# A change to a kernel

A Trainium2 kernel in raw Bass. Each change is traced through the code before it is run; then its result is given, and at the end why.

## The inputs

From the reference program:

~~~python
kernel_name = 'mk_prb_d1_jaxref_r4_e43d69'
_drawn_inputs = setup_inputs
def setup_inputs(seed: int=0):
    np.random.seed(seed)
    _w = jnp.asarray
    def _L0_attn_setup():
        import jax, jax.numpy as jnp
        import numpy as np
        import math
        D_MODEL = 256
        NUM_HEADS = 16
        D_HEAD = D_MODEL // NUM_HEADS
        N_FREQ = D_HEAD // 2 + 1
        COMPRESSION_RATIO = 0.5
        def _spectral_filter(t, mask):
            tf = jnp.fft.rfft(t, axis=-1)
            tf = tf * mask
            return jnp.fft.irfft(tf, n=t.shape[-1], axis=-1).astype(t.dtype)
        key = jax.random.key(seed)
        k_x, k_qkv, k_out, k_b, k_m = jax.random.split(key, 5)
        B, S = (2, 512)
        x = jax.random.normal(k_x, (B, S, D_MODEL), dtype=jnp.float32)
        w_qkv = jax.random.normal(k_qkv, (D_MODEL, 3 * D_MODEL), dtype=jnp.float32) / math.sqrt(D_MODEL)
        w_out = jax.random.normal(k_out, (D_MODEL, D_MODEL), dtype=jnp.float32) / math.sqrt(D_MODEL)
        b_out = jax.random.normal(k_b, (D_MODEL,), dtype=jnp.float32) * 0.01
        init_logit = math.log(COMPRESSION_RATIO / (1.0 - COMPRESSION_RATIO))
        mask_logits = init_logit + 0.1 * jax.random.normal(k_m, (N_FREQ,), dtype=jnp.float32)
        return {'x': x, 'w_qkv': w_qkv, 'w_out': w_out, 'b_out': b_out, 'mask_logits': mask_logits}
    _L0_attn_in = _L0_attn_setup()
    def _L0_ffn_setup():
        import jax, jax.numpy as jnp
        import numpy as np
        import math
        BETA = 0.9
        THRESHOLD = 1.0
        NUM_STEPS = 5
        ALPHA = 2.0
        @jax.custom_vjp
        def spike_fn(u):
            return (u > 0).astype(u.dtype)
        def _spike_fwd(u):
            return (spike_fn(u), u)
        def _spike_bwd(u, g):
            s = jnp.pi / 2.0 * ALPHA * u
            return (g * (ALPHA / 2.0) / (1.0 + s * s),)
        spike_fn.defvjp(_spike_fwd, _spike_bwd)
        key = jax.random.key(seed)
        k1, k2, k3 = jax.random.split(key, 3)
        n_embd = 256
        x = jax.random.normal(k1, (4, 512, n_embd), dtype=jnp.float32)
        W_fc = jax.random.normal(k2, (4 * n_embd, n_embd), dtype=jnp.float32) / math.sqrt(n_embd)
        W_proj = jax.random.normal(k3, (n_embd, 4 * n_embd), dtype=jnp.float32) / math.sqrt(4 * n_embd)
        return {'x': x, 'W_fc': W_fc, 'W_proj': W_proj}
    _L0_ffn_in = _L0_ffn_setup()
    _d = {'L0_attn_x': _L0_attn_in['x'], 'L0_attn_w_qkv': _L0_attn_in['w_qkv'], 'L0_attn_w_out': _L0_attn_in['w_out'], 'L0_attn_b_out': _L0_attn_in['b_out'], 'L0_attn_mask_logits': _L0_attn_in['mask_logits'], 'L0_ffn_W_fc': _L0_ffn_in['W_fc'], 'L0_ffn_W_proj': _L0_ffn_in['W_proj']}
    _x0 = _d['L0_attn_x']
    _d['L0_attn_x'] = jax.random.normal(jax.random.fold_in(jax.random.key(seed), 1), (2, 2048, 256), dtype=_x0.dtype)
    del _x0
    return _d
def setup_inputs(seed=0):
    import zlib
    import numpy as np
    out = dict(_drawn_inputs(seed))
    spreads = {}
    factors = {'L0_attn_b_out': 7.009, 'L0_attn_mask_logits': 35.705}
    for name, (base, spread) in spreads.items():
        noise = np.random.default_rng([zlib.crc32(name.encode()), seed]).standard_normal(out[name].shape)
        drawn = base * np.exp(spread * noise) if base else spread * noise
        out[name] = jnp.asarray(drawn.astype(out[name].dtype))
    for name, factor in factors.items():
        out[name] = (out[name] * factor).astype(out[name].dtype)
    return out
~~~

## The kernel

This version passes the check below. Parts that the changes do not touch are left out, as marked.

~~~python
from contextlib import ExitStack
import numpy as np
import concourse.bass as bass
from concourse import mybir
P = 128
B, S, D = 2, 2048, 256
H, DH = 16, 16
F = 4 * D
NF = DH // 2 + 1
TOK = B * S
KC = D // P
NT = TOK // P
TB = S // P
BLK = 512
NB = TOK // BLK
KT = BLK // P
QB = 2 * H * DH // P
FC = F // P
HALF = S // 2
ROWS = 4 * DH + 2
UNITS = 2 * TB
STEPS = 2 * TB
LEAD = 8
FIRST_MAX = 2 * (UNITS - LEAD)
LAG = 2
FIRST = 6
PS = 4
QK_BANKS = 2
AHEAD = [0, 4, 8, 8]
USES = 5
STACK = 6 * 16
SIDE = 4 * DH
SPIKES = 5
BETA = 0.9
EPS = 1e-5
SCALE = float(DH) ** -0.5
# ... lines 37 to 39 left out
ALU = mybir.AluOpType
ACT = mybir.ActivationFunctionType
AX = mybir.AxisListType.X
def build(nc, x, wqk, wv, wout, bout, logits, wfc, wproj, basis, eye, out):
    with ExitStack() as ctx:
        def sb(name, shape, dt=F32):
            return ctx.enter_context(nc.sbuf_tensor(name, shape, dt))
        def sem(name):
            return ctx.enter_context(nc.semaphore(name))
        qk_dram = nc.dram_tensor("qk_scratch", [2, H, 2, DH, TOK], F32, kind="Internal").ap()
        zero_dram = nc.dram_tensor("zero_scratch", [2, S], F32, kind="Internal").ap()
        xnT = sb("xnT", [P, KC, TOK])
        v_all = sb("v_all", [P, NT, D])
        attn = sb("attn", [P, NT, D])
        counts = sb("counts", [P, NT, D], BF16)
        qst = [sb(f"qst{i}", [ROWS, S], F32R) for i in range(2)]
        kst = [sb(f"kst{i}", [ROWS, S], F32R) for i in range(2)]
        qup = sb("qup", [P, S], F32R)
        kup = [sb(f"kup{i}", [P, HALF], F32R) for i in range(2)]
        probs = sb("probs", [P, PS, HALF])
# ... lines 60 to 62 left out
        wout_sb = sb("wout_sb", [P, KC, D])
        bout_sb = sb("bout_sb", [P, D])
        ident = sb("ident", [P, P])
        relu_sb = sb("relu_sb", [P, FC, P])
        hid_sb = sb("hid_sb", [P, FC, P])
        y_sb = sb("y_sb", [P, D])
        lif = sb("lif", [P, 7, D])
        o_sb = sb("o_sb", [P, 2, TB // 2, 32])
        pmax = sb("pmax", [P, TB, 4])
        nmax = sb("nmax", [P, 8])
        shift = sb("shift", [P, 16])
        shiftT = sb("shiftT", [16, P])
        rden = sb("rden", [P, TB // 2])
        stats = sb("stats", [P, KT, 6])
        meanvar = sb("meanvar", [P, KT, 2])
        rstd = sb("rstd", [P, 5, KT])
        carrier = sb("carrier", [P, 2])
        filt = sb("filt", [P, 3, NF])
        x_in = attn[:, 0:2 * KT, :].rearrange("p (b k) d -> p b k d", b=2)
        x_norm = attn[:, 2 * KT:4 * KT, :].rearrange("p (b k) d -> p b k d", b=2)
        xb = probs[:, 0:2, :].rearrange("p b (c t) -> p b c t", c=KC)
        hilo = [t.rearrange("p (c t) -> p c t", c=2) for t in
                (probs[:, 2, :], probs[:, 3, :], relu_sb[:, :, :].rearrange("p f t -> p (f t)"),
                 hid_sb[:, :, :].rearrange("p f t -> p (f t)"))]
        early = counts[:, :, :].bitcast(F32).rearrange("p a b -> p (a b)")
        basis_sb = early[:, 0:NF * P].rearrange("p (f e) -> p f e", f=NF)
# ... lines 89 to 92 left out
        at += KC * QB * P
        wv_sb = early[:, at:at + KC * D].rearrange("p (c e) -> p c e", c=KC)
        at += KC * D
        filter_sb = early[:, at:at + P]
        assert at + 2 * P <= NT * D // 2
        filter_acc = [filter_sb, early[:, at + P:at + 2 * P]]
        x_end = [t[:, :, :].rearrange("p f t -> p (f t)").rearrange("p (k d) -> p k d", k=KT)
                 for t in (relu_sb, hid_sb)]
        attn_end = v_all[:, 0:2 * KT, :].rearrange("p (b k) d -> p b k d", b=2)
        attnT_end = v_all[:, 2 * KT:4 * KT, :].rearrange("p (b k) d -> p b (k d)", b=2)
        out_end = v_all[:, 4 * KT:6 * KT, :].rearrange("p (b k) d -> p b k d", b=2)
        ring = ctx.enter_context(nc.psum_tensor("ring", [P, 3, HALF], F32))
        banks = ctx.enter_context(nc.psum_tensor("banks", [P, 2, BLK], F32))
        po, misc = banks[:, 0, :], banks[:, 1, :]
        even_slot, max_slot, odd_slot = (ring[:, k, :] for k in range(3))
        end_slot = [even_slot, odd_slot]
        def score_slot(g):
            return ring[:, (4 * (g // 2) + g % 2) % 3, :]
        def unit_slot(g):
            return ring[:, (4 * (g // 2) + 2 + g % 2) % 3, :]
        mx = max_slot.rearrange("p (c e) -> p c e", c=2)
        proj_end = [max_slot.rearrange("p (k d) -> p k d", k=KT),
                    banks[:, :, :].rearrange("p b (c d) -> p (b c) d", c=2)]
        ident_in = sem("ident_in")
        logits_in = sem("logits_in")
        const_in = sem("const_in")
        late_in = sem("late_in")
        preset = sem("preset")
        zero_out = sem("zero_out")
# ... lines 122 to 150 left out
        pv_done = sem("pv_done")
        vst_ready = sem("vst_ready")
        po_taken = sem("po_taken")
        misc_full = sem("misc_full")
        misc_taken = sem("misc_taken")
        den_ready = sem("den_ready")
        normalised = sem("normalised")
        squared = sem("squared")
        lif_step = sem("lif_step")
        lif_done = sem("lif_done")
        end_x = [sem(f"end_x{i}") for i in range(2)]
        end_staged = sem("end_staged")
        end_spikes = sem("end_spikes")
        end_tr = sem("end_tr")
        end_trT = sem("end_trT")
        end_proj = sem("end_proj")
        end_base = sem("end_base")
        end_sum = sem("end_sum")
        end_out = [sem(f"end_out{i}") for i in range(2)]
        x_blocks = x.rearrange("b (n k p) d -> (b n) p k d", k=KT, p=P)
        out_blocks = out.rearrange("b (n k p) d -> (b n) p k d", k=KT, p=P)
        def use(i, k):
            return USES * i + 3 + k
        SHIFT_1, DOWN, SHIFT_0, UP_A, UP_B = range(USES)
        shift_out = misc[0:16, 3 * P:4 * P]
        def qk_psum(w):
            return banks[:, w % QK_BANKS, :]
        block = ctx.enter_context(nc.Block())
        @block.sync
        def _(sp):
            def load_x(t, p):
                sp.dma_start(x_in[:, p], x_blocks[t]).then_inc(x_landed[p], 16)
            load_x(0, 0)
            sp.dma_start(filt[:, 0, :], logits.partition_broadcast(P)).then_inc(logits_in, 16)
            sp.dma_start(ident[:], eye).then_inc(ident_in, 16)
            sp.dma_start(basis_sb, basis).then_inc(const_in, 16)
            sp.dma_start(wqk_raw, wqk).then_inc(const_in, 16)
# ... lines 188 to 194 left out
            def store_block(t):
                for w in range(QB):
                    g = w % 2
                    sp.wait_ge(lo_done, QB * t + w + 1 + QK_BANKS)
                    for part in range(2):
                        dst = qk_dram[w // 2, g * 8:(g + 1) * 8, part, :, bass.ds(t * BLK, BLK)]
                        sp.dma_start(dst, hilo[w][:, part, :]).then_inc(stored[w], 16)
            def load_stack(h, b):
                tok = slice(b * S, (b + 1) * S)
                for part in range(2):
                    for dup in range(2):
                        r = (2 * part + dup) * DH
                        sp.dma_start(qst[b][r:r + DH, :].bitcast(F32), qk_dram[0, h, part, :, tok]).then_inc(stack_in[b], 16)
                for dup in range(2):
                    r = dup * 2 * DH
                    src = qk_dram[1, h, :, :, tok].rearrange("r d t -> (r d) t")
                    sp.dma_start(kst[b][r:r + 2 * DH, :].bitcast(F32), src).then_inc(stack_in[b], 16)
            def load_upper_keys(h, b):
                for dup in range(2):
                    r = SIDE + dup * 2 * DH
                    src = qk_dram[1, h, :, :, b * S:(b + 1) * S].rearrange("r d (u c e) -> (r d) u c e", u=2, c=2)
                    sp.dma_start(kup[b][r:r + 2 * DH, :].rearrange("p (u e) -> p u e", u=2).bitcast(F32),
                                 src[:, :, 1, :]).then_inc(kup_in[b], 16)
            def load_upper_queries(h, b, half):
                cols = slice(half * HALF, (half + 1) * HALF)
                for part in range(2):
                    for dup in range(2):
                        r = SIDE + (2 * part + dup) * DH
                        src = qk_dram[0, h, part, :, b * S + half * HALF:b * S + (half + 1) * HALF]
                        sp.dma_start(qup[r:r + DH, cols].bitcast(F32), src).then_inc(qup_in[half], 16)
            def store_shift(n, b, half):
                sp.wait_ge(misc_taken, n[1] + 1)
                for r in range(2):
                    dst = qst[b][4 * DH + r:4 * DH + r + 1, half * HALF:(half + 1) * HALF]
                    sp.dma_start(dst.bitcast(F32), shiftT[8 * r:8 * r + 8, :]).then_inc(shift_in, 16)
            def next_x(t, p):
                sp.wait_ge(ln_done, t + 1)
                load_x(t + 2, p)
            with sp.Fori(0, NB // 4) as n:
                for p in range(2):
                    next_x(2 * n + p, p)
                    store_block(2 * n + p)
            for t in range(NB // 2, NB):
# ... lines 238 to 248 left out
                if t == NB // 2:
                    sp.dma_start(wfc_sb[:], wfc.rearrange("(c p) e -> p c e", p=P)).then_inc(late_in, 16)
                if t == NB // 2 + 1:
                    sp.dma_start(wproj_sb[:], wproj.rearrange("(c p) e -> p c e", p=P)).then_inc(late_in, 16)
                if t == NB // 2 + 2:
                    sp.dma_start(wout_sb[:], wout.rearrange("(c p) e -> p c e", p=P)).then_inc(late_in, 16)
                    sp.dma_start(bout_sb[:], bout.partition_broadcast(P)).then_inc(late_in, 16)
            store_shift((0, 0), 0, 0)
            for w in range(QB):
                sp.wait_ge(stored[w], 32 * (NB + 1))
            def head(h, b, last=False):
                i = 2 * h + b
                if not last:
                    sp.wait_ge(exp_done, STEPS * i + 2)
                    load_stack(h + b, 1 - b)
                    load_upper_keys(h + b, 1 - b)
                    load_upper_queries(h + b, 1 - b, 0)
                store_shift((None, use(i, SHIFT_1)), b, 1)
                if not last:
                    sp.wait_ge(mx_ready, FIRST_MAX + STEPS * i + LEAD)
                    load_upper_queries(h + b, 1 - b, 1)
                    store_shift((None, use(i, SHIFT_0)), 1 - b, 0)
            for h in range(H - 1):
                for b in range(B):
                    head(h, b)
            head(H - 1, 0)
            head(H - 1, 1, last=True)
            def end_load(t, p):
                sp.dma_start(x_end[p], x_blocks[t]).then_inc(end_x[p], 16)
            sp.wait_ge(misc_full, use(NT - 1, DOWN) + 1)
            end_load(0, 0)
            end_load(1, 1)
            def end_store(t, p):
                sp.wait_ge(end_sum, t + 3)
                sp.dma_start(out_blocks[t], out_end[:, p]).then_inc(end_out[p], 16)
            with sp.Fori(0, NB // 2 - 1) as n:
                for p in range(2):
                    t = 2 * n + p
                    sp.wait_ge(end_spikes, t + 1)
                    end_load(t + 2, p)
                    end_store(t, p)
            for t in range(NB - 2, NB):
                end_store(t, t % 2)
            for p in range(2):
                sp.wait_ge(end_out[p], 16 * (NB // 2 + 1))
        @block.gpsimd
        def _(pool):
            pool.memset(probs[0:1, 3, :], 0.0).then_inc(preset, 1)
            pool.wait_ge(preset, 1)
            pool.memset(lif[:, 4, :], 0.0).then_inc(preset, 1)
            for i in range(2):
# ... lines 300 to 307 left out
            pool.sem_inc(lo_done, QK_BANKS)
            pool.sem_inc(mx_taken, 2)
            pool.sem_inc(exp_done, 2)
            pool.sem_inc(pv_done, PS)
            for w in range(QB):
                pool.sem_inc(stored[w], 32)
            for s in range(2):
                pool.sem_inc(end_out[s], 16)
            pool.sem_inc(squared, 2)
            for free in (v_taken, lif_done):
                pool.sem_inc(free, 1)
            for free in (end_tr, end_trT, end_proj, end_sum):
                pool.sem_inc(free, 2)
            with pool.Fori(0, NB // 2) as n:
                for p in range(2):
                    t = 2 * n + p
                    pool.wait_ge(xb_ready, t + 1)
                    pool.tensor_copy(xnT[:, :, bass.ds(t * BLK, BLK)], xb[:, p]).then_inc(xnt_copied, 1)
            def stage_v(h, b, after):
                pool.wait_ge(pv_done, after)
                pool.tensor_copy(vst[b][:, :, 0:DH],
                                 v_all[:, b * TB:(b + 1) * TB, bass.ds(h * DH, DH)]).then_inc(vst_ready, 1)
            pool.wait_ge(v_taken, NB + 1)
            stage_v(0, 0, PS)
            mem, decayed, upd, acc, zeros, *spks = (lif[:, k, :] for k in range(7))
            LIF_LINKS = 4 * (SPIKES - 1) + 2
            def square(tile, part, k):
                c = slice(part * FC // 2, (part + 1) * FC // 2)
                pool.wait_ge(misc_taken, use(tile - 1, k) + 1)
                pool.tensor_tensor(hid_sb[:, c], relu_sb[:, c], relu_sb[:, c], ALU.mult).then_inc(squared, 1)
            square(0, 0, UP_A)
            def head(h, b, last=False):
                i = 2 * h + b
                if not last:
                    stage_v(h + b, 1 - b, STEPS * i + PS)
                square(i, 1, UP_B)
                n = LIF_LINKS * i
                pool.wait_ge(misc_taken, use(i, DOWN) + 1)
                pool.tensor_tensor(acc, zeros, zeros, ALU.add)
                pool.tensor_scalar(spks[0], y_sb[:], 1.0, None, ALU.is_gt)
                pool.tensor_scalar(decayed, y_sb[:], BETA, None, ALU.mult).then_inc(lif_step, 1)
                for step in range(1, SPIKES):
                    pool.wait_ge(lif_step, n + 1)
                    pool.tensor_tensor(upd, decayed, y_sb[:], ALU.add).then_inc(lif_step, 1)
                    pool.wait_ge(lif_step, n + 2)
                    pool.tensor_tensor(mem, upd, spks[(step + 1) % 2], ALU.subtract).then_inc(lif_step, 1)
                    pool.wait_ge(lif_step, n + 3)
                    pool.tensor_tensor(acc, acc, spks[(step + 1) % 2], ALU.add).then_inc(lif_step, 1)
                    pool.tensor_scalar(spks[step % 2], mem, 1.0, None, ALU.is_gt)
                    pool.tensor_scalar(decayed, mem, BETA, None, ALU.mult).then_inc(lif_step, 1)
                    n += 4
                pool.wait_ge(lif_step, n + 1)
                pool.tensor_tensor(acc, acc, spks[(SPIKES - 1) % 2], ALU.add).then_inc(lif_step, 1)
                pool.wait_ge(lif_step, n + 2)
                pool.tensor_tensor(carrier[:, 1:2], zeros[:, 0:1], zeros[:, 0:1], ALU.add)
                pool.tensor_copy(counts[:, bass.ds(i, 1), :].rearrange("p a d -> p (a d)"), acc).then_inc(lif_done, 1)
                if not last:
                    square(i + 1, 0, UP_A)
# ... lines 366 to 371 left out
        def _(act):
            act.wait_ge(logits_in, 16)
            act.activation(filt[:, 1, :], filt[:, 0, :], ACT.Exp, scale=-1.0).then_inc(filt_act, 1)
            def deviation(t):
                act.wait_ge(var_ready, t + 1)
                act.activation(rstd[:, 1, :], rstd[:, 0, :], ACT.Sqrt).then_inc(std_ready, 1)
            def take_transposed(t, p):
                act.wait_ge(tr_done, t + 1 + 2)
                act.wait_ge(xnt_copied, t + 1)
                act.activation(xb[:, p], even_slot.rearrange("p (c e) -> p c e", c=KC),
                               ACT.Copy).then_inc(xb_ready, 1)
            def take_high(t):
                for w in range(QB):
                    act.wait_ge(qk_ready, QB * t + w + 1)
                    act.wait_ge(stored[w], 32 * (t + 1))
                    act.activation(hilo[w][:, 0, :].bitcast(F32R), qk_psum(w), ACT.Copy).then_inc(hi_ready, 1)
            def take_v(t):
                act.wait_ge(v_ready, t + 1)
                act.activation(v_all[:, bass.ds(t * KT, KT), :], odd_slot.rearrange("p (k d) -> p k d", k=KT),
                               ACT.Copy).then_inc(v_taken, 1)
            def take_shift(u, landed):
                act.wait_ge(misc_full, u + 1)
                act.wait_ge(shift_in, 32 * landed)
                act.activation(shiftT[:, :].bitcast(F32R), shift_out, ACT.Copy).then_inc(misc_taken, 1)
# ... lines 396 to 417 left out
            def exponentials(g, s):
                act.wait_ge(score_ready, g + 1)
                act.wait_ge(pv_done, g + 1)
                act.activation(probs[:, s % PS, :], score_slot(g), ACT.Exp, scale=SCALE).then_inc(exp_done, 1)
# ... lines 422 to 426 left out
            def head(h, b, last=False):
                i = 2 * h + b
                for s in range(FIRST, STEPS + FIRST):
                    if s == 10:
                        take_up(i, 1, UP_B)
                    if s == 12:
                        take_shift(use(i, SHIFT_1), 2 * i + 1)
                    if s == 26:
                        act.wait_ge(misc_full, use(i, DOWN) + 1)
                        act.wait_ge(lif_done, i + 1)
                        act.activation(y_sb[:], misc[:, 0:D], ACT.Copy).then_inc(misc_taken, 1)
                    if s == 28 and not last:
                        take_shift(use(i, SHIFT_0), 2 * i + 2)
                    if s == 34 and not last:
                        take_up(i + 1, 0, UP_A)
                    if s < STEPS or not last:
                        exponentials(STEPS * i + s, s)
# ... lines 444 to 449 left out
                exponentials(s, s)
            for h in range(H - 1):
                for b in range(B):
                    head(h, b)
            head(H - 1, 0)
            head(H - 1, 1, last=True)
            with act.Fori(0, NB // 2) as n:
                for p in range(2):
                    t = 2 * n + p
                    act.wait_ge(end_tr, t + 3)
                    act.wait_ge(end_proj, t + 1)
                    act.activation(attnT_end[:, p], end_slot[p], ACT.Copy).then_inc(end_trT, 1)
        @block.tensor
        def _(pe):
            def transpose_block(t, p):
                pe.wait_ge(ln_done, t + 1)
                for c in range(KC):
                    for k in range(KT):
                        mm = pe.transpose(even_slot[:, c * BLK + k * P:c * BLK + (k + 1) * P],
                                          x_norm[:, p, k, c * P:(c + 1) * P], ident[:])
                mm.then_inc(tr_done, 1)
            def fold_filter():
                pe.wait_ge(const_in, 48)
                pe.wait_ge(filt_dve, NF + 2)
                for w in range(QB):
                    for c in range(KC):
                        mm = pe.matmul(odd_slot[:, c * BLK + w * P:c * BLK + (w + 1) * P],
                                       wqk_raw[:, w, c * P:(c + 1) * P], filter_acc[(NF - 1) % 2],
                                       start=True, stop=True)
                mm.then_inc(fold_done, 1)
            def first_max(n):
                tile, chunk, c = n // 4, n % 4, n % 2
# ... lines 482 to 507 left out
            def next_transpose(t, p):
                pe.wait_ge(xb_ready, t)
                transpose_block(t, p)
# ... lines 511 to 520 left out
            def first_shift():
                pe.wait_ge(shift_split, 1)
                pe.wait_ge(lo_done, QB * NB + QK_BANKS)
                pe.matmul(shift_out, shift[:], ident[:], start=True, stop=True).then_inc(misc_full, 1)
# ... lines 525 to 537 left out
            def transpose_shift(n, u):
                pe.wait_ge(shift_split, n + 1)
                pe.wait_ge(misc_taken, u)
                pe.matmul(shift_out, shift[:], ident[:], start=True, stop=True)
# ... lines 542 to 563 left out
            def taken(g):
                return FIRST_MAX + 2 + g + 1
# ... lines 566 to 615 left out
            def down(f):
                return pe.matmul(misc[:, 0:D], hid_sb[:, f, :], wproj_sb[:, f, :],
                                 start=(f == 0), stop=(f == FC - 1))
            def head(h, b, last=False):
                i = 2 * h + b
                def beside(s):
                    if s == 6:
                        up(i, 6)
                    if s == 8:
                        up(i, 7).then_inc(misc_full, 1)
                    if s == 10:
                        transpose_shift(2 * i + 1, use(i, SHIFT_1))
                        pe.wait_ge(squared, 2 * i + 3)
                        down(0).then_inc(misc_full, 1)
                    if s == 12:
                        pe.wait_ge(misc_taken, use(i, DOWN))
                        down(1)
                    if s in (14, 16):
                        down((s - 10) // 2)
                    if s == 18:
                        pe.wait_ge(squared, 2 * i + 4)
                        down(4)
                    if s in (20, 22):
                        down((s - 10) // 2)
                    if s == 24:
                        down(7).then_inc(misc_full, 1)
                    if last:
                        return
                    if s == 26:
                        transpose_shift(2 * i + 2, use(i, SHIFT_0))
                        up(i + 1, 0).then_inc(misc_full, 1)
                    if s == 28:
                        pe.wait_ge(misc_taken, use(i, UP_A))
                        up(i + 1, 1)
                    if s == 30:
                        up(i + 1, 2)
                    if s == 32:
                        up(i + 1, 3).then_inc(misc_full, 1)
                    if s == 34:
                        pe.wait_ge(misc_taken, use(i, UP_B))
                        up(i + 1, 4)
                    if s == 36:
                        up(i + 1, 5)
                for s in range(FIRST, STEPS + FIRST, 2):
                    pair(h, b, s, last, lambda: beside(s))
            for n in range(chunk, 2 * (UNITS - LEAD)):
                first_max(n)
            pe.wait_ge(v_taken, NB + 1)
            pe.wait_ge(late_in, 64)
            pe.wait_ge(xnt_copied, NB + 2)
            def first_up(s):
                if s == 0:
                    pe.wait_ge(misc_taken, use(-1, UP_A))
                    up(0, 0)
                    up(0, 1)
                if s == 2:
                    up(0, 2)
                    up(0, 3).then_inc(misc_full, 1)
                if s == 4:
                    pe.wait_ge(misc_taken, use(-1, UP_B))
                    up(0, 4)
                    up(0, 5)
            for s in range(0, FIRST, 2):
                pair(0, 0, s, beside=lambda: first_up(s))
            for h in range(H - 1):
                for b in range(B):
                    head(h, b)
            head(H - 1, 0)
            head(H - 1, 1, last=True)
            def end_transpose(t, p):
                pe.wait_ge(end_staged, t + 1)
                pe.wait_ge(end_trT, t + 1)
                for c in range(KC):
                    for k in range(KT):
                        mm = pe.transpose(end_slot[p][:, c * BLK + k * P:c * BLK + (k + 1) * P],
                                          attn_end[:, p, k, c * P:(c + 1) * P], ident[:])
                mm.then_inc(end_tr, 1)
            def end_project(t, p):
                pe.wait_ge(end_trT, t + 3)
                pe.wait_ge(end_sum, t + 1)
                for k in range(KT):
                    for c in range(KC):
                        mm = pe.matmul(proj_end[p][:, k, :],
                                       attnT_end[:, p, c * BLK + k * P:c * BLK + (k + 1) * P], wout_sb[:, c, :],
                                       start=(c == 0), stop=(c == KC - 1))
                mm.then_inc(end_proj, 1)
            end_transpose(0, 0)
            with pe.Fori(0, NB // 2 - 1) as n:
                for p in range(2):
                    t = 2 * n + p
                    end_transpose(t + 1, 1 - p)
                    end_project(t, p)
            end_transpose(NB - 1, 1)
            end_project(NB - 2, 0)
            end_project(NB - 1, 1)
        @block.vector
        def _(dve):
            LN_LINKS = 7
            def normalise(t, n, p):
                base = LN_LINKS * t
                dve.wait_ge(x_landed[p], 16 * (n + 1))
                for k in range(KT):
                    last = dve.bn_stats(stats[:, k, :], x_in[:, p, k, :])
                last.then_inc(ln_step, 1)
                dve.wait_ge(ln_step, base + 1)
                dve.memset(carrier[:, 0:1], 0.0)
                for k in range(KT):
                    last = dve.bn_aggr(meanvar[:, k, :], stats[:, k, :])
                last.then_inc(ln_step, 1)
                dve.wait_ge(ln_step, base + 2)
                dve.tensor_scalar(rstd[:, 0, :], meanvar[:, :, 1], EPS, None, ALU.add).then_inc(var_ready, 1)
                dve.wait_ge(std_ready, t + 1)
                dve.reciprocal(rstd[:, 2, :], rstd[:, 1, :]).then_inc(ln_step, 1)
                dve.wait_ge(ln_step, base + 3)
                dve.tensor_tensor(rstd[:, 3, :], rstd[:, 2, :], rstd[:, 2, :], ALU.mult).then_inc(ln_step, 1)
                dve.wait_ge(ln_step, base + 4)
                dve.tensor_tensor(rstd[:, 4, :], rstd[:, 3, :], rstd[:, 0, :], ALU.mult).then_inc(ln_step, 1)
                dve.wait_ge(ln_step, base + 5)
                dve.tensor_scalar(rstd[:, 3, :], rstd[:, 4, :], -0.5, 1.5, ALU.mult, ALU.add).then_inc(ln_step, 1)
                dve.wait_ge(ln_step, base + 6)
                dve.tensor_tensor(rstd[:, 4, :], rstd[:, 3, :], rstd[:, 2, :], ALU.mult).then_inc(ln_step, 1)
                dve.wait_ge(ln_step, base + 7)
                dve.wait_ge(tr_done, t + 1)
                for k in range(KT):
                    last = dve.tensor_scalar(x_norm[:, p, k, :], x_in[:, p, k, :], meanvar[:, k, 0:1],
                                             rstd[:, 4, k:k + 1], ALU.subtract, ALU.mult)
                last.then_inc(ln_done, 1)
            def build_filter():
                dve.wait_ge(filt_act, 1)
                dve.tensor_scalar(filt[:, 2, :], filt[:, 1, :], 1.0, None, ALU.add).then_inc(filt_dve, 1)
                dve.wait_ge(filt_dve, 1)
                dve.reciprocal(filt[:, 0, :], filt[:, 2, :]).then_inc(filt_dve, 1)
                dve.wait_ge(filt_dve, 2)
                dve.wait_ge(const_in, 48)
                for f in range(NF):
                    to, gate = filter_acc[f % 2], filt[:, 0, f:f + 1]
                    if f == 0:
                        dve.tensor_scalar(to, basis_sb[:, f, :], gate, None, ALU.mult).then_inc(filt_dve, 1)
                    else:
                        dve.wait_ge(filt_dve, f + 2)
                        dve.scalar_tensor_tensor(out=to, in0=basis_sb[:, f, :], scalar=gate, in1=filter_acc[1 - f % 2],
                                                 op0=ALU.mult, op1=ALU.add).then_inc(filt_dve, 1)
            def first_max(n):
                tile, chunk = n // 4, n % 4
                dve.wait_ge(mx_ready, n + 1)
                dve.tensor_reduce(pmax[:, tile, chunk:chunk + 1], mx[:, n % 2, :], AX, ALU.max).then_inc(mx_taken, 1)
            def unit_max(g, s):
                unit = (s - LEAD) % UNITS
                tile, first = unit // 2, 2 * (unit % 2)
                dve.wait_ge(mx_ready, FIRST_MAX + g + 1)
                dve.tensor_reduce(pmax[:, tile, first:first + 2],
                                  unit_slot(g).rearrange("p (c e) -> p c e", c=2), AX, ALU.max).then_inc(mx_taken, 1)
            def low_parts(t, n=None):
                for w in range(QB):
# ... lines 770 to 773 left out
                    dve.tensor_tensor(hilo[w][:, 1, :].bitcast(F32R), qk_psum(w), hilo[w][:, 0, :],
                                      ALU.subtract).then_inc(lo_done, 1)
            def split_shift(link, n, half, chunks=None):
                if link == 0:
                    dve.wait_ge(mx_taken, chunks + 2)
# ... lines 779 to 781 left out
                    dve.wait_ge(max_step, 2 * n + 1)
                    dve.tensor_copy(shift[:, 0:8].bitcast(F32R), nmax[:]).then_inc(max_step, 1)
                if link == 2:
                    dve.wait_ge(max_step, 2 * n + 2)
                    dve.tensor_tensor(shift[:, 8:16].bitcast(F32R), nmax[:], shift[:, 0:8],
                                      ALU.subtract).then_inc(shift_split, 1)
            normalise(0, 0, 0)
            build_filter()
            normalise(1, 0, 1)
            with dve.Fori(0, NB // 4) as n:
                for p in range(2):
                    t = 2 * n + p
                    low_parts(t)
# ... lines 795 to 808 left out
            for n in range(chunk, 2 * (UNITS - LEAD)):
                first_max(n)
            def take_output(h, b, half):
                n = 2 * (2 * h + b) + half
                dve.wait_ge(pv_done, (n + 1) * TB + PS)
                dve.transpose(o_sb[:, half, :, :].rearrange("p t e -> p (t e)"),
                              po[:, half * D:(half + 1) * D]).then_inc(po_taken, 1)
            def normalise_output(h, b, half):
                n = 2 * (2 * h + b) + half
                dve.wait_ge(po_taken, n + 1)
                dve.reciprocal(rden[:], o_sb[:, half, :, DH]).then_inc(den_ready, 1)
                dve.wait_ge(den_ready, n + 1)
                first = b * TB + half * (TB // 2)
                dve.tensor_tensor(attn[:, first:first + TB // 2, bass.ds(h * DH, DH)], o_sb[:, half, :, 0:DH],
                                  rden[:, :].rearrange("p (t a) -> p t a", a=1).broadcast_to([P, TB // 2, DH]),
                                  ALU.mult).then_inc(normalised, 1)
            for s in range(FIRST):
                unit_max(s, s)
            def head(h, b, last=False):
                i = 2 * h + b
                for s in range(FIRST, STEPS + FIRST):
                    g = STEPS * i + s
                    if s == TB + LAG:
                        take_output(h, b, 0)
                    if s == STEPS + LAG:
                        take_output(h, b, 1)
                    for half, start in ((1, LEAD), (0, LEAD + TB)):
                        if s == start and (half or not last):
                            for link in range(3):
                                split_shift(link, 2 * i + 2 - half, half, FIRST_MAX + g)
                    if s < LEAD or not last:
                        unit_max(g, s)
                    if s == TB + LAG:
                        normalise_output(h, b, 0)
                    if s == STEPS + LAG:
                        normalise_output(h, b, 1)
            for h in range(H - 1):
                for b in range(B):
                    head(h, b)
            head(H - 1, 0)
            head(H - 1, 1, last=True)
            def end_stage(t, p):
                dve.wait_ge(end_tr, t + 1)
                dve.tensor_copy(attn_end[:, p], attn[:, bass.ds(t * KT, KT), :]).then_inc(end_staged, 1)
            def end_base_of(t, n, p):
                dve.wait_ge(end_x[p], 16 * (n + 1))
                dve.wait_ge(end_out[p], 16 * n + 16)
                dve.scalar_tensor_tensor(out=out_end[:, p], in0=counts[:, bass.ds(t * KT, KT), :],
                                         scalar=1.0 / SPIKES, in1=x_end[p],
                                         op0=ALU.mult, op1=ALU.add).then_inc(end_spikes, 1)
                dve.wait_ge(end_spikes, t + 1)
                dve.tensor_tensor(out_end[:, p], out_end[:, p],
                                  bout_sb[:, :].rearrange("p (k d) -> p k d", k=1).broadcast_to([P, KT, D]),
                                  ALU.add).then_inc(end_base, 1)
            def end_add(t, p):
                dve.wait_ge(end_base, t + 1)
                dve.wait_ge(end_proj, t + 3)
                dve.tensor_tensor(out_end[:, p], proj_end[p], out_end[:, p], ALU.add).then_inc(end_sum, 1)
            dve.wait_ge(normalised, 2 * NT)
            dve.wait_ge(pv_done, STEPS * NT + PS)
            end_stage(0, 0)
            end_stage(1, 1)
            dve.wait_ge(late_in, 64)
            dve.wait_ge(lif_done, NT)
            with dve.Fori(0, NB // 2 - 1) as n:
                for p in range(2):
                    t = 2 * n + p
                    end_base_of(t, n, p)
                    end_stage(t + 2, p)
                    end_add(t, p)
            end_base_of(NB - 2, NB // 2 - 1, 0)
            end_add(NB - 2, 0)
            dve.wait_ge(lif_done, NT + 1)
            end_base_of(NB - 1, NB // 2 - 1, 1)
            end_add(NB - 1, 1)
def filter_basis():
    e = np.arange(DH)
    one = np.zeros((NF, DH, DH))
    for f in range(NF):
        weight = 1.0 if f in (0, DH // 2) else 2.0
        one[f] = weight / DH * np.cos(2 * np.pi * f * (e[:, None] - e[None, :]) / DH)
    full = np.zeros((P, NF, P), np.float32)
    for g in range(P // DH):
        full[g * DH:(g + 1) * DH, :, g * DH:(g + 1) * DH] = one.transpose(1, 0, 2)
    return full
def kernel(L0_attn_x, L0_attn_w_qkv, L0_attn_w_out, L0_attn_b_out, L0_attn_mask_logits, L0_ffn_W_fc, L0_ffn_W_proj):
# ... lines 895 to 912 left out
    args = {
        name: nc.dram_tensor(name, a.shape, mybir.dt.from_np(a.dtype), kind="ExternalInput").ap()
        for name, a in arrays.items()
    }
    out = nc.dram_tensor("out", (B, S, D), F32, kind="ExternalOutput").ap()
# ... lines 918 to 921 left out
~~~

## The check

Each version is built for the chip and then run in the instruction-level simulator with its race detector on. The run must end, and the outputs must be finite and agree with the reference within bounds. A version can fail by a data race, a semaphore race, a deadlock, NaN or inf, wrong values, a read of memory that it has not written, or a refusal by the build. The simulator fills memory that was never written with NaN and refuses most reads of bytes that still belong to an earlier tile.

## Change 1, to the kernel above

~~~diff
--- before.py
+++ after.py
@@ -50,7 +50,7 @@
         zero_dram = nc.dram_tensor("zero_scratch", [2, S], F32, kind="Internal").ap()
         xnT = sb("xnT", [P, KC, TOK])
         v_all = sb("v_all", [P, NT, D])
-        attn = sb("attn", [P, NT, D])
+        attnT = sb("attnT", [P, KC, TOK])
         counts = sb("counts", [P, NT, D], BF16)
         qst = [sb(f"qst{i}", [ROWS, S], F32R) for i in range(2)]
         kst = [sb(f"kst{i}", [ROWS, S], F32R) for i in range(2)]
@@ -68,6 +68,8 @@
         y_sb = sb("y_sb", [P, D])
         lif = sb("lif", [P, 7, D])
         o_sb = sb("o_sb", [P, 2, TB // 2, 32])
+        o_scaled = sb("o_scaled", [P, TB // 2, 32])
+        o_turned = [sb(f"o_turned{i}", [P, D]) for i in range(2)]
         pmax = sb("pmax", [P, TB, 4])
         nmax = sb("nmax", [P, 8])
         shift = sb("shift", [P, 16])
@@ -78,8 +80,8 @@
         rstd = sb("rstd", [P, 5, KT])
         carrier = sb("carrier", [P, 2])
         filt = sb("filt", [P, 3, NF])
-        x_in = attn[:, 0:2 * KT, :].rearrange("p (b k) d -> p b k d", b=2)
-        x_norm = attn[:, 2 * KT:4 * KT, :].rearrange("p (b k) d -> p b k d", b=2)
+        x_in = attnT[:, 0, 0:2 * KT * D].rearrange("p (b k d) -> p b k d", b=2, k=KT)
+        x_norm = attnT[:, 0, 2 * KT * D:4 * KT * D].rearrange("p (b k d) -> p b k d", b=2, k=KT)
         xb = probs[:, 0:2, :].rearrange("p b (c t) -> p b c t", c=KC)
         hilo = [t.rearrange("p (c t) -> p c t", c=2) for t in
                 (probs[:, 2, :], probs[:, 3, :], relu_sb[:, :, :].rearrange("p f t -> p (f t)"),
@@ -96,23 +98,17 @@
         filter_sb = early[:, at:at + P]
         assert at + 2 * P <= NT * D // 2
         filter_acc = [filter_sb, early[:, at + P:at + 2 * P]]
-        x_end = [t[:, :, :].rearrange("p f t -> p (f t)").rearrange("p (k d) -> p k d", k=KT)
-                 for t in (relu_sb, hid_sb)]
-        attn_end = v_all[:, 0:2 * KT, :].rearrange("p (b k) d -> p b k d", b=2)
-        attnT_end = v_all[:, 2 * KT:4 * KT, :].rearrange("p (b k) d -> p b (k d)", b=2)
-        out_end = v_all[:, 4 * KT:6 * KT, :].rearrange("p (b k) d -> p b k d", b=2)
+        ends = [xnT[:, t // 4, (t % 4) * KT * D:(t % 4 + 1) * KT * D].rearrange("p (k d) -> p k d", k=KT) for t in range(NB)]
         ring = ctx.enter_context(nc.psum_tensor("ring", [P, 3, HALF], F32))
         banks = ctx.enter_context(nc.psum_tensor("banks", [P, 2, BLK], F32))
         po, misc = banks[:, 0, :], banks[:, 1, :]
         even_slot, max_slot, odd_slot = (ring[:, k, :] for k in range(3))
-        end_slot = [even_slot, odd_slot]
         def score_slot(g):
             return ring[:, (4 * (g // 2) + g % 2) % 3, :]
         def unit_slot(g):
             return ring[:, (4 * (g // 2) + 2 + g % 2) % 3, :]
         mx = max_slot.rearrange("p (c e) -> p c e", c=2)
-        proj_end = [max_slot.rearrange("p (k d) -> p k d", k=KT),
-                    banks[:, :, :].rearrange("p b (c d) -> p (b c) d", c=2)]
+        proj_end = [ring[:, k, :].rearrange("p (k d) -> p k d", k=KT) for k in range(3)]
         ident_in = sem("ident_in")
         logits_in = sem("logits_in")
         const_in = sem("const_in")
@@ -158,15 +154,15 @@
         squared = sem("squared")
         lif_step = sem("lif_step")
         lif_done = sem("lif_done")
-        end_x = [sem(f"end_x{i}") for i in range(2)]
-        end_staged = sem("end_staged")
-        end_spikes = sem("end_spikes")
-        end_tr = sem("end_tr")
-        end_trT = sem("end_trT")
+        o_blank = sem("o_blank")
+        out_turned = sem("out_turned")
+        out_moved = [sem(f"out_moved{i}") for i in range(B)]
+        end_x = [sem(f"end_x{i}") for i in range(NB)]
+        end_bias = sem("end_bias")
         end_proj = sem("end_proj")
         end_base = sem("end_base")
         end_sum = sem("end_sum")
-        end_out = [sem(f"end_out{i}") for i in range(2)]
+        end_out = sem("end_out")
         x_blocks = x.rearrange("b (n k p) d -> (b n) p k d", k=KT, p=P)
         out_blocks = out.rearrange("b (n k p) d -> (b n) p k d", k=KT, p=P)
         def use(i, k):
@@ -227,6 +223,14 @@
                 for r in range(2):
                     dst = qst[b][4 * DH + r:4 * DH + r + 1, half * HALF:(half + 1) * HALF]
                     sp.dma_start(dst.bitcast(F32), shiftT[8 * r:8 * r + 8, :]).then_inc(shift_in, 16)
+            def move_output(i, half):
+                n, h, b = 2 * i + half, i // 2, i % 2
+                sp.wait_ge(out_turned, n + 1)
+                row, col = h * DH % P, b * S + half * HALF
+                dst = attnT[row:row + DH, h * DH // P, col:col + HALF].rearrange("e (t j q) -> e t j q", j=4, q=32)
+                for j in range(4):
+                    src = o_turned[half][32 * j:32 * j + DH, :].rearrange("e (t q) -> e t q", q=32)
+                    sp.dma_start(dst[:, :, j, :], src).then_inc(out_moved[b], 16)
             def next_x(t, p):
                 sp.wait_ge(ln_done, t + 1)
                 load_x(t + 2, p)
@@ -263,34 +267,29 @@
                     load_stack(h + b, 1 - b)
                     load_upper_keys(h + b, 1 - b)
                     load_upper_queries(h + b, 1 - b, 0)
+                if i:
+                    move_output(i - 1, 1)
                 store_shift((None, use(i, SHIFT_1)), b, 1)
                 if not last:
                     sp.wait_ge(mx_ready, FIRST_MAX + STEPS * i + LEAD)
                     load_upper_queries(h + b, 1 - b, 1)
+                else:
+                    sp.wait_ge(misc_full, use(i - 1, UP_B) + 1)
+                    for t in range(NB):
+                        sp.dma_start(ends[t], x_blocks[t]).then_inc(end_x[t], 16)
+                move_output(i, 0)
+                if not last:
                     store_shift((None, use(i, SHIFT_0)), 1 - b, 0)
             for h in range(H - 1):
                 for b in range(B):
                     head(h, b)
             head(H - 1, 0)
             head(H - 1, 1, last=True)
-            def end_load(t, p):
-                sp.dma_start(x_end[p], x_blocks[t]).then_inc(end_x[p], 16)
-            sp.wait_ge(misc_full, use(NT - 1, DOWN) + 1)
-            end_load(0, 0)
-            end_load(1, 1)
-            def end_store(t, p):
-                sp.wait_ge(end_sum, t + 3)
-                sp.dma_start(out_blocks[t], out_end[:, p]).then_inc(end_out[p], 16)
-            with sp.Fori(0, NB // 2 - 1) as n:
-                for p in range(2):
-                    t = 2 * n + p
-                    sp.wait_ge(end_spikes, t + 1)
-                    end_load(t + 2, p)
-                    end_store(t, p)
-            for t in range(NB - 2, NB):
-                end_store(t, t % 2)
-            for p in range(2):
-                sp.wait_ge(end_out[p], 16 * (NB // 2 + 1))
+            move_output(B * H - 1, 1)
+            for t in range(NB):
+                sp.wait_ge(end_sum, t + 1)
+                sp.dma_start(out_blocks[t], ends[t]).then_inc(end_out, 16)
+            sp.wait_ge(end_out, 16 * NB)
         @block.gpsimd
         def _(pool):
             pool.memset(probs[0:1, 3, :], 0.0).then_inc(preset, 1)
@@ -311,13 +310,9 @@
             pool.sem_inc(pv_done, PS)
             for w in range(QB):
                 pool.sem_inc(stored[w], 32)
-            for s in range(2):
-                pool.sem_inc(end_out[s], 16)
             pool.sem_inc(squared, 2)
             for free in (v_taken, lif_done):
                 pool.sem_inc(free, 1)
-            for free in (end_tr, end_trT, end_proj, end_sum):
-                pool.sem_inc(free, 2)
             with pool.Fori(0, NB // 2) as n:
                 for p in range(2):
                     t = 2 * n + p
@@ -341,6 +336,13 @@
                 if not last:
                     stage_v(h + b, 1 - b, STEPS * i + PS)
                 square(i, 1, UP_B)
+                if last:
+                    pool.wait_ge(late_in, 64)
+                    for t in range(NB):
+                        pool.wait_ge(end_x[t], 16)
+                        pool.tensor_tensor(ends[t], ends[t],
+                                           bout_sb[:, :].rearrange("p (k d) -> p k d", k=1).broadcast_to([P, KT, D]),
+                                           ALU.add).then_inc(end_bias, 1)
                 n = LIF_LINKS * i
                 pool.wait_ge(misc_taken, use(i, DOWN) + 1)
                 pool.tensor_tensor(acc, zeros, zeros, ALU.add)
@@ -453,12 +455,6 @@
                     head(h, b)
             head(H - 1, 0)
             head(H - 1, 1, last=True)
-            with act.Fori(0, NB // 2) as n:
-                for p in range(2):
-                    t = 2 * n + p
-                    act.wait_ge(end_tr, t + 3)
-                    act.wait_ge(end_proj, t + 1)
-                    act.activation(attnT_end[:, p], end_slot[p], ACT.Copy).then_inc(end_trT, 1)
         @block.tensor
         def _(pe):
             def transpose_block(t, p):
@@ -682,32 +678,16 @@
                     head(h, b)
             head(H - 1, 0)
             head(H - 1, 1, last=True)
-            def end_transpose(t, p):
-                pe.wait_ge(end_staged, t + 1)
-                pe.wait_ge(end_trT, t + 1)
-                for c in range(KC):
-                    for k in range(KT):
-                        mm = pe.transpose(end_slot[p][:, c * BLK + k * P:c * BLK + (k + 1) * P],
-                                          attn_end[:, p, k, c * P:(c + 1) * P], ident[:])
-                mm.then_inc(end_tr, 1)
-            def end_project(t, p):
-                pe.wait_ge(end_trT, t + 3)
-                pe.wait_ge(end_sum, t + 1)
+            for t in range(NB):
+                pe.wait_ge(out_moved[t * BLK // S], 16 * 4 * 2 * H)
+                if t >= 3:
+                    pe.wait_ge(end_sum, t - 2)
                 for k in range(KT):
+                    tok = t * BLK + k * P
                     for c in range(KC):
-                        mm = pe.matmul(proj_end[p][:, k, :],
-                                       attnT_end[:, p, c * BLK + k * P:c * BLK + (k + 1) * P], wout_sb[:, c, :],
+                        mm = pe.matmul(proj_end[t % 3][:, k, :], attnT[:, c, tok:tok + P], wout_sb[:, c, :],
                                        start=(c == 0), stop=(c == KC - 1))
                 mm.then_inc(end_proj, 1)
-            end_transpose(0, 0)
-            with pe.Fori(0, NB // 2 - 1) as n:
-                for p in range(2):
-                    t = 2 * n + p
-                    end_transpose(t + 1, 1 - p)
-                    end_project(t, p)
-            end_transpose(NB - 1, 1)
-            end_project(NB - 2, 0)
-            end_project(NB - 1, 1)
         @block.vector
         def _(dve):
             LN_LINKS = 7
@@ -785,6 +765,7 @@
                     dve.wait_ge(max_step, 2 * n + 2)
                     dve.tensor_tensor(shift[:, 8:16].bitcast(F32R), nmax[:], shift[:, 0:8],
                                       ALU.subtract).then_inc(shift_split, 1)
+            dve.memset(o_scaled[:, :, DH:32], 0.0).then_inc(o_blank, 1)
             normalise(0, 0, 0)
             build_filter()
             normalise(1, 0, 1)
@@ -818,10 +799,21 @@
                 dve.wait_ge(po_taken, n + 1)
                 dve.reciprocal(rden[:], o_sb[:, half, :, DH]).then_inc(den_ready, 1)
                 dve.wait_ge(den_ready, n + 1)
-                first = b * TB + half * (TB // 2)
-                dve.tensor_tensor(attn[:, first:first + TB // 2, bass.ds(h * DH, DH)], o_sb[:, half, :, 0:DH],
+                dve.tensor_tensor(o_scaled[:, :, 0:DH], o_sb[:, half, :, 0:DH],
                                   rden[:, :].rearrange("p (t a) -> p t a", a=1).broadcast_to([P, TB // 2, DH]),
                                   ALU.mult).then_inc(normalised, 1)
+                dve.wait_ge(normalised, n + 1)
+                if n >= 2:
+                    past = n // 2 - 1
+                    dve.wait_ge(out_moved[past % 2], 64 * (2 * (past // 2) + half + 1))
+                else:
+                    dve.wait_ge(o_blank, 1)
+                dve.transpose(o_turned[half][:], o_scaled[:, :, :].rearrange("p t e -> p (t e)")).then_inc(out_turned, 1)
+            def end_base_of(t):
+                dve.wait_ge(end_bias, t + 1)
+                dve.wait_ge(lif_done, min(4 * t + 5, NT + 1))
+                dve.scalar_tensor_tensor(out=ends[t], in0=counts[:, t * KT:(t + 1) * KT, :], scalar=1.0 / SPIKES,
+                                         in1=ends[t], op0=ALU.mult, op1=ALU.add).then_inc(end_base, 1)
             for s in range(FIRST):
                 unit_max(s, s)
             def head(h, b, last=False):
@@ -840,6 +832,9 @@
                         unit_max(g, s)
                     if s == TB + LAG:
                         normalise_output(h, b, 0)
+                    if last and s == TB + LAG + 1:
+                        for t in range(NB - 1):
+                            end_base_of(t)
                     if s == STEPS + LAG:
                         normalise_output(h, b, 1)
             for h in range(H - 1):
@@ -847,40 +842,11 @@
                     head(h, b)
             head(H - 1, 0)
             head(H - 1, 1, last=True)
-            def end_stage(t, p):
-                dve.wait_ge(end_tr, t + 1)
-                dve.tensor_copy(attn_end[:, p], attn[:, bass.ds(t * KT, KT), :]).then_inc(end_staged, 1)
-            def end_base_of(t, n, p):
-                dve.wait_ge(end_x[p], 16 * (n + 1))
-                dve.wait_ge(end_out[p], 16 * n + 16)
-                dve.scalar_tensor_tensor(out=out_end[:, p], in0=counts[:, bass.ds(t * KT, KT), :],
-                                         scalar=1.0 / SPIKES, in1=x_end[p],
-                                         op0=ALU.mult, op1=ALU.add).then_inc(end_spikes, 1)
-                dve.wait_ge(end_spikes, t + 1)
-                dve.tensor_tensor(out_end[:, p], out_end[:, p],
-                                  bout_sb[:, :].rearrange("p (k d) -> p k d", k=1).broadcast_to([P, KT, D]),
-                                  ALU.add).then_inc(end_base, 1)
-            def end_add(t, p):
+            end_base_of(NB - 1)
+            for t in range(NB):
                 dve.wait_ge(end_base, t + 1)
-                dve.wait_ge(end_proj, t + 3)
-                dve.tensor_tensor(out_end[:, p], proj_end[p], out_end[:, p], ALU.add).then_inc(end_sum, 1)
-            dve.wait_ge(normalised, 2 * NT)
-            dve.wait_ge(pv_done, STEPS * NT + PS)
-            end_stage(0, 0)
-            end_stage(1, 1)
-            dve.wait_ge(late_in, 64)
-            dve.wait_ge(lif_done, NT)
-            with dve.Fori(0, NB // 2 - 1) as n:
-                for p in range(2):
-                    t = 2 * n + p
-                    end_base_of(t, n, p)
-                    end_stage(t + 2, p)
-                    end_add(t, p)
-            end_base_of(NB - 2, NB // 2 - 1, 0)
-            end_add(NB - 2, 0)
-            dve.wait_ge(lif_done, NT + 1)
-            end_base_of(NB - 1, NB // 2 - 1, 1)
-            end_add(NB - 1, 1)
+                dve.wait_ge(end_proj, t + 1)
+                dve.tensor_tensor(ends[t], proj_end[t % 3], ends[t], ALU.add).then_inc(end_sum, 1)
 def filter_basis():
     e = np.arange(DH)
     one = np.zeros((NF, DH, DH))
~~~

### Trace

1. The diff in order.
 - `attn` becomes `attnT [P, KC, TOK]`, 32 KiB per partition either way. `o_scaled` (1 KiB) and two `o_turned` (1 KiB each) are added.
 - `x_in` and `x_norm` move to chunk 0 of `attnT`. `ends[t]` are eight views of `xnT`. `proj_end` becomes the three ring slots.
 - Semaphores: `o_blank`, `out_turned`, `out_moved[2]`, eight `end_x`, `end_bias` and a single `end_out` are new; `end_staged`, `end_spikes`, `end_tr` and `end_trT` go.
 - SP gains `move_output`, the early end loads and a new store tail. Pool loses presets and gains the bias adds. ACT loses the end copies. PE projects from `attnT`. DVE gains a memset, `o_scaled`, a second transpose and `end_base_of`.

2. Shapes. `x_in` takes columns 0:2048 of chunk 0 and `x_norm` 2048:4096, so both fit in TOK = 4096. `ends[7]` is `xnT[:, 1, 3072:4096]`, which ends exactly at the edge. Growth is 3 KiB; lines 60 to 62 hide tensors, so the total cannot be formed.

3. Does the second transpose put values where PE expects them? The old code read `o_sb[32j+q, half, t, e]` as token t*128 + 32j + q. The DVE transpose works in 32×32 blocks, as the Trainium skill's Vector engine page states, so `o_turned[32j+e, 32t+q]` holds feature e of that token. `dst[:, :, j, :]` is `attnT[row+e, h*DH//P, col + t*128 + 32j + q]`. For h=9, row = 144 % 128 = 16 and the chunk is 1, which is feature 144. Both sides are [16, 8, 32], with partitions in dim 0 only. The projection contracts features against `wout_sb[:, c, :]`, so the values agree.

4. Are all bytes written before they are read? The transpose reads all 32 columns of `o_scaled`. Columns 16:32 come from `dve.memset(o_scaled[:, :, DH:32], 0.0)`, waited through `o_blank` at n=0 and n=1. Columns 0:16 come from the multiply, waited through `normalised >= n+1`, whose only increments are one per n. Rows 16:32 of each `o_turned` group are written and not moved. By the end, 16 heads × 16 rows fill both chunks of `attnT`. Nothing unwritten is read.

5. Can a move overwrite live `x_in` or `x_norm`? The first move needs `out_turned >= 1`, which follows DVE's `pv_done` wait. PE's PV work comes after all its block transposes, and DVE's normalisation reads fed those through `ln_done`. That chain covers the old readers.

6. Can the end loads overwrite `xnT` while the up-projection reads it? In head 31 the wait is `misc_full >= use(30, UP_B)+1` = 150+3+4+1 = 158. Uses run: first shift 0, UP_A 1, UP_B 2, then five per head. In head 31, `up(31,7).then_inc(misc_full, 1)` is use 157, giving 158. Matmuls complete in program order per the skill, and no later `up` exists because `beside` returns when `last`. The load is covered.

7. End arithmetic. Pool waits `late_in >= 64` and `end_x[t] >= 16`, then adds the bias and increments `end_bias`. DVE waits `end_bias >= t+1` and `lif_done >= min(4t+5, 33)`: t=0 needs 5 (preset 1 plus tiles 0 to 3), t=6 needs 29, t=7 needs 33. The add waits `end_base >= t+1` and `end_proj >= t+1`; SP stores after `end_sum >= t+1`. All end views are SBUF, legal for Pool; `proj_end` is PSUM and goes only to DVE, as its single PSUM input.

8. Ring reuse at the end. t=3 reuses slot 0 after `end_sum >= 1`, and t=7 reuses slot 1 after `end_sum >= 5`, the add for t=4. Both are right. The first use of each slot rests on the last score reads; `pair` and `times_v` are partly left out, so their exact waits are unseen.

9. Is there a cycle? SP in head i issues move(i-1,1) early; DVE produced it at s=34 of head i-1, global step 32i+2. DVE waits for move(i-1,0) at s=18 of head i, and SP issued that in head i-1. In the last head DVE at s=19 waits for Pool's bias adds, which need ACT's UP_B at s=10 and the SP loads after PE's s=8. None of these needs DVE to pass s=19. No cycle appears in the printed lines.

10. How is `o_turned[half]` protected from reuse? For n >= 2 DVE waits `out_moved[past % 2] >= 64 * (2*(past//2) + half + 1)`. Each move adds 4 DMAs × 16 = 64.
 - n=2: past=0, half 0, `out_moved[0] >= 64`.
 - n=3: past=0, half 1, `out_moved[0] >= 128`.
 - n=4: past=1, half 0, `out_moved[1] >= 64`.
 - n=6: past=2, half 0, `out_moved[0] >= 192`.
 - n=62: past=30, half 0, `out_moved[0] >= 64*31 = 1984`.
 The totals are correct in count, but the semaphore is indexed by b, so both halves of one head share it.

11. Can increments other than move(0,0)'s meet the wait for 64 at n=2? DVE reaches that wait at s=18 of head 1. SP issues move(0,0) in head 0 and move(0,1) early in head 1, once `out_turned >= 2`. DVE makes that increment at s=34 of head 0, about sixteen steps before the n=2 wait. At n=1 the transpose waits for `o_blank` in place of `out_moved`, so it does not require move(0,0) to have landed. SP itself never waits on `out_moved`. Move(0,1)'s four DMAs may therefore be in flight with move(0,0)'s four when DVE waits for 64.

12. Does something else order them? The waits SP executes between the two moves are `misc_taken` for SHIFT_0 and `exp_done` for head 1; neither is shown depending on completion of move(0,0). ACT's `shift_in` wait counts the shift stores, not the moves. Sharing SP's queue does not help: the Trainium skill's DMA page says completion is not FIFO per issuing engine, and that two DMAs in flight on one semaphore can fill each other's count. One engine may finish its part of move(0,1) before another finishes move(0,0), reaching 64 early. DVE could then overwrite `o_turned[0]` while it is being read.

13. The odd waits do not suffer this. At n=3 the value 128 is both moves in full, and the next increment to `out_moved[0]` is move(2,0), which needs DVE past n=3. The final PE wait, 16*4*2*H = 2048 = 32 moves × 64, is also a full total, as is `end_out >= 128`. The fault recurs at every even n from 2 to 62.

14. Weighing. Layout, end arithmetic, `xnT` reuse and wait order hold on the printed lines. The even-n wait on `out_moved` can be met by the other half's increments, first at n=2, and no printed line orders them. The possible data overwrite is a consequence of that same wait, so the semaphore race is met first. The forecast is that the race detector reports a semaphore race; the remaining doubt is whether it treats same-queue DMA increments as ordered.

Verdict before the run: it fails with a semaphore race (chance of passing: 20 in 100).

### Result

The version failed with a semaphore race.

~~~text
SemaphoreRace: DVE (I-23091) waits for semaphore $154 out_moved0 >= 1984, which can be met by SP (I-1322) (incremented it to 1936), SP (I-1323) (incremented it to 1952), SP (I-1324) (incremented it to 1968), SP (I-1325) (incremented it to 1984) and also by SP (I-1330) (incremented it to 2000), SP (I-1331) (incremented it to 2016), SP (I-1332) (incremented it to 2032), SP (I-1333) (incremented it to 2048): on hardware the wait may pass after either.
~~~

## Trying a fix

Steps 10 to 12 found it. The reported DVE wait is n=62: `out_moved0 >= 1984` counts move(30,0), I-1322 to I-1325, while I-1330 to I-1333 are move(30,1). Each batch and half needs its own semaphore.

~~~diff
--- before.py
+++ after.py
@@ -157,5 +157,5 @@
         o_blank = sem("o_blank")
         out_turned = sem("out_turned")
-        out_moved = [sem(f"out_moved{i}") for i in range(B)]
+        out_moved = [sem(f"out_moved{i}") for i in range(2 * B)]
         end_x = [sem(f"end_x{i}") for i in range(NB)]
         end_bias = sem("end_bias")
@@ -231,5 +231,5 @@
                 for j in range(4):
                     src = o_turned[half][32 * j:32 * j + DH, :].rearrange("e (t q) -> e t q", q=32)
-                    sp.dma_start(dst[:, :, j, :], src).then_inc(out_moved[b], 16)
+                    sp.dma_start(dst[:, :, j, :], src).then_inc(out_moved[2 * b + half], 16)
             def next_x(t, p):
                 sp.wait_ge(ln_done, t + 1)
@@ -680,5 +680,5 @@
             head(H - 1, 1, last=True)
             for t in range(NB):
-                pe.wait_ge(out_moved[t * BLK // S], 16 * 4 * 2 * H)
+                pe.wait_ge(out_moved[t * BLK // HALF], 16 * 4 * H)
                 if t >= 3:
                     pe.wait_ge(end_sum, t - 2)
@@ -806,5 +806,5 @@
                 if n >= 2:
                     past = n // 2 - 1
-                    dve.wait_ge(out_moved[past % 2], 64 * (2 * (past // 2) + half + 1))
+                    dve.wait_ge(out_moved[2 * (past % 2) + half], 64 * (past // 2 + 1))
                 else:
                     dve.wait_ge(o_blank, 1)
~~~

Each DVE wait now equals every increment issued so far on its semaphore; the next, from move(i+1, half), needs an `out_turned` count that follows the wait. PE needs 1024, which is 16 moves of 64, for the half that holds block t, and `t * BLK // HALF` gives 0 to 3. Two more semaphores are needed. A fault hidden behind this one, likely at the ring's first reuse, is the main remaining risk. Chance of passing: 85 in 100.

The patched version passed the check.

The run confirms that the patch removes the reported race and that the check finds no other fault; it was not run on a chip. It cures the fault at the cost of two semaphores and adds no wait. It keeps the whole change: SP can still issue one half's move while the other half's is in flight. PE now waits only for the half that holds block `t`. No run tested that hunk alone. The try's "Each batch and half needs its own semaphore" and "Two more semaphores are needed" ask for more than the fault does. One semaphore per half, with the totals recounted, would also serve DVE's waits, because move(i, half) needs the `out_turned` increment that follows the wait for move(i-1, half). That version was not run.

## Why change 1 failed

A wait must not be reachable by different sets of increments that nothing orders. The rule comes from the message, and the Trainium skill's DMA page supports it. Before the change there was nothing to count here: DVE wrote the scaled output straight into `attn`, with no move by DMA.

A chip could meet this fault too: the DMA page reports such shared counts filling early on trn2. DVE could then overwrite `o_turned[0]` under an unfinished read. Not run on a chip.

The trace in hindsight. The forecast was right, and steps 10 to 12 decided it.

The result settles the doubt in step 14: the checker did not treat the increments of these two moves, both issued by SP, as ordered. The message names only n=62. The run therefore does not bear out n=2 as the first place, in steps 11, 12 and 14, nor "every even n from 2 to 62" in step 13. In each earlier head, `load_stack` is issued after move(i-1,0), and `unit_max` from s=8 on takes scores of the tile that it loads. A wait for that load may already show DVE at s=18 that move(i-1,0) has landed, but the lines that would hold it are left out. The last head issues no such load.

Step 8's first use of the ring slots, and step 5's place of the PV work, rested on partly left-out lines. The patched version, which keeps both, passed.

To carry over. When DMA moves from two alternating buffers share one semaphore, check whether the second buffer's move can be in flight while an engine waits for a partial total meant for the first. A semaphore per buffer closes it if the next move into that count is ordered after the wait, or after the moves that the wait counts.
